# A change to a kernel

A Trainium2 kernel in raw Bass. Each change is traced through the code before it is run; then its result is given, and at the end why.

## The inputs

From the reference program:

~~~python
kernel_name = 'mk_gnn_preln_d4_gnn_r8_b3ed9d'
~~~

The reference program's inputs, by name, type and shape:

~~~text
x: float32 [6250, 128]
src: int32 [106250]
dst: int32 [106250]
edge_attr3_1x20: float32 [106250, 1, 20]
edge_weight: float32 [106250]
edge_weight1: float32 [106250, 1]
L0_gnn_W_in: float32 [128, 128]
L0_gnn_W_f1: float32 [20, 128]
L0_gnn_b_f1: float32 [128]
L0_gnn_W_f2: float32 [128, 128]
L0_gnn_b_f2: float32 [128]
L0_gnn_W_o1: float32 [128, 128]
L0_gnn_b_o1: float32 [128]
L0_gnn_W_o2: float32 [128, 128]
L0_gnn_b_o2: float32 [128]
L1_gnn_W: float32 [128, 128]
L1_gnn_a_src: float32 [128]
L1_gnn_a_dst: float32 [128]
L2_gnn_weight: float32 [128, 128]
L2_gnn_bias: float32 [128]
L3_gnn_W0: float32 [128, 128]
L3_gnn_b0: float32 [128]
L3_gnn_W1: float32 [128, 128]
L3_gnn_b1: float32 [128]
L3_gnn_prelu_w: float32 [128]
L3_gnn_mixing: float32 [3, 1]
~~~

## The kernel

This version passes the check below. Parts that the changes do not touch are left out, as marked.

~~~python
from contextlib import ExitStack
import numpy as np
import concourse.bass as bass
from concourse import mybir
F32 = mybir.dt.float32
BF16 = mybir.dt.bfloat16
I32 = mybir.dt.int32
ALU = mybir.AluOpType
ACT = mybir.ActivationFunctionType
AX = mybir.AxisListType
P = 128
D = 128
TILES = 8
CHUNK = P * TILES
# ... lines 15 to 32 left out
class Spot:
    def __init__(self, i, k):
        self.c = i * TURN + k
        self.r, self.use, self.k = k % ROWS, i * (TURN // ROWS) + k // ROWS, k % 2
# ... lines 37 to 39 left out
    def from_tile(self, t):
        return bass.ds(self.c * TILES + t, TILES - t)
    def column(self, t):
        return bass.ds(self.c * TILES + t, 1)
class Mix:
    def __init__(self, n, dense, loaded, stored, counts, chunks, before):
        self.n, self.dense, self.loaded, self.stored, self.counts = n, dense, loaded, stored, counts
        self.built, self.thin, self.chunks = dense - loaded, TILES - dense, chunks
        self.index = before.index + 1 if before else 0
        self.rows0 = before.rows0 + before.thin if before else 0
        self.made0 = before.made0 + before.built * chunks if before else 0
        self.spread0 = (before.spread0 + before.dense * chunks if before else 0) + 1
    def made(self, c, j):
        return c * self.built + (j + self.made0)
    def spread(self, c, t):
        return c * self.dense + (t + self.spread0)
    def applied(self, group):
        return group + self.index * (self.chunks // GROUP)
    def rows(self, use):
        return use * (16 * self.thin) + 16 * (self.rows0 * (self.chunks // ROWS))
# ... lines 60 to 64 left out
def build_program(nc, a, out):
    N, _ = a["x"].shape
    E_COLS = a["src"].shape[1]
# ... lines 68 to 86 left out
    PLANE = HIS * SEG
# ... lines 88 to 97 left out
    with ExitStack() as ctx:
# ... lines 99 to 116 left out
        ew = sb("ew", E_COLS)
# ... lines 118 to 122 left out
        S = [sb(f"S{k}", CHUNK) for k in range(2)]
# ... lines 124 to 126 left out
        dense = [arena[:, behind + 7 * CHUNK - 3 * PLANE:], arena[:, 0:3 * PLANE]]
        assert 3 * PLANE <= behind
        dloc = [sb(f"dloc{k}", TILES) for k in range(2)]
        ident = sb("ident", P)
        iota = sb("iota", P)
# ... lines 132 to 173 left out
        earlier = stage[:, 2 * CHUNK:3 * CHUNK]
# ... lines 175 to 210 left out
        psB = pb("psB", 1024)
# ... lines 212 to 215 left out
        iota_ps = psB[:, 512:512 + P]
# ... lines 217 to 258 left out
        l1 = sems("l1", "hot hist counted dloc onehot diag masked mx st old_row old_col t1 t2 pair top_diag edge toprow zde leak arg0 "
                        "arg decay_arg top_new ex ex_copied decay decay_copied scaled_rows weights nm nm_sb tr scaled added")
        lw = {n: sems(f"l{n}", "dloc onehot sums added") for n in (2, 3, 4)}
# ... lines 262 to 268 left out
        LOADS = [(t[:, :], what) for t, what in (
            (dst_i, a["dst"]), (src_i, a["src"]), (ew, a["ew"]), (cut, a["cut"]), (W["in"], a["w_in"]), (W["f2"], a["w_f2"]),
# ... lines 271 to 273 left out
        LOADS += [(rowb[n][:, :], what.to_broadcast([P, D])) for n, what in (
            ("bf2", a["b_f2"]), ("bo2", a["b_o2"]), ("asrc", a["a_src"]), ("adst", a["a_dst"]), ("gc", a["b_gc"]), ("b0", a["b_0"]),
            ("b1", a["b_1"]), ("slope", a["slope"]))]
        LOADS += [(mix[:, 0:MIX], a["mixing"].to_broadcast([P, MIX]))]
# ... lines 278 to 346 left out
        def tiles(ap, n=TILES):
            return ap.rearrange("p (t f) -> p t f", t=n)
        def over_tiles(ap):
            return ap.unsqueeze(1).to_broadcast([P, TILES, ap.shape[1]])
        def over_blocks(ap):
            return ap.unsqueeze(1).to_broadcast([P, BJ, ap.shape[1]])
        def along(ap, n):
            return ap.unsqueeze(2).to_broadcast([P, ap.shape[1], n])
        def slot(st):
            return st.k if st.w is None else 0
        def hot(st):
            return (S[0], S[1], big[3], big[4])[st.r if st.w is None else 0]
# ... lines 359 to 378 left out
        def dense_at(g, t, place):
            return dense[g][:, t * PLANE:(t + 1) * PLANE]\
# ... lines 381 to 383 left out
        def hots(m, b):
            return (lohots16[b], keyhots16[b]) if m.counts else (lohots[b], keyhots[b])
# ... lines 386 to 395 left out
        def _(sp):
            sp.dma_start(tiles(X[:, 0:FULL * D], FULL),
# ... lines 398 to 405 left out
            def write_table(n):
                def one(j):
                    reached(sp, nd[n]["rows"], j + 1)
                    sp.dma_start(tables[n][bass.ds(j * BW, BW), :].rearrange("(b p) f -> p b f", p=P),
                                 tiles(stage[:, batch(j)], BJ)).then_inc(table_out, 16)
# ... lines 411 to 418 left out
            def load_edges(st):
# ... lines 420 to 422 left out
                sp.dma_start(src_row[st.r], a["src_row"][:, bass.ds(st.c * CHUNK, CHUNK)]
                             .to_broadcast([P, CHUNK])).then_inc(rows_at[st.r], 16)
                sp.dma_start(attr[st.r][0:RBF, :], a["attr"][:, bass.ds(st.c * CHUNK, CHUNK)]).then_inc(rows_at[st.r], 16)
                sp.dma_start(dst_row[st.r], a["dst_row"][:, bass.ds(st.c * CHUNK, CHUNK)]
                             .to_broadcast([P, CHUNK])).then_inc(rows_at[st.r], 16)
# ... lines 428 to 437 left out
            for q in range(SUMS):
                sp.dma_start(sums_dram[q].rearrange("(p n) f -> p (n f)", p=P).rearrange("p (k z) -> p k z", k=16),
                             zeros.unsqueeze(1).to_broadcast([P, 16, ACC // 16])).then_inc(sums_clear, 16)
# ... lines 441 to 445 left out
            for j in range(NJ):
                if j >= 2:
                    reached(sp, nd[1]["tr"], j - 1)
                for q in range(SUMS):
                    sp.dma_start(tiles(sums_at[j % 2][q], BJ), sums_dram[q][j * BW:(j + 1) * BW, :]
                                 .rearrange("(b p) f -> p b f", p=P)).then_inc(sums_in[j % 2], 16)
            sp.wait_ge(pro["scores"], 1)
            sp.dma_start(tables[1][0:NPAD, :].rearrange("(b p) f -> p b f", p=P),
                         tiles(stage[:, 0:BLOCKS * TW], BLOCKS)).then_inc(table_out, 16)
# ... lines 455 to 457 left out
            def load_thin_indices(n):
                m = mixes[n]
                def turn(i):
                    for k in range(TURN):
# ... lines 462 to 466 left out
                        sp.dma_start(idx[at.r][:, m.dense:TILES], a["src"][:, at.from_tile(m.dense)]).then_inc(midx[at.r], 16)
# ... lines 468 to 475 left out
            def store_adjacency(m, at):
                sp.wait_ge(mixed["kept"], m.made(at.group * GROUP + (GROUP - 1), m.built))
                sp.dma_start(adjacency_of(at.group), dense[at.g][:, 0:STORED * PLANE]).then_inc(adj_moved[at.g], 16)
            def load_adjacency(m, at):
# ... lines 480 to 484 left out
                sp.dma_start(dense[at.g][:, 0:STORED * PLANE], adjacency_of(at.group)).then_inc(adj_moved[at.g], 16)
# ... lines 486 to 493 left out
            for j in range(NJ):
                reached(sp, nd[5]["resid"], j + 1)
                last = min((j + 1) * BJ, FULL)
                sp.dma_start(out[j * BW:last * P, :].rearrange("(b p) f -> p b f", p=P),
                             tiles(X[:, j * BW:last * D], last - j * BJ)).then_inc(out_done, 16)
# ... lines 499 to 502 left out
        def _(pool):
            pool.memset(ident[:, :], 0.0).then_inc(pool_consts, 1)
            pool.memset(ones[:, :], 1.0).then_inc(pool_consts, 1)
            pool.iota(iota_i[:, :], pattern=[[1, P]], base=0, channel_multiplier=0).then_inc(pool_consts, 1)
            pool.iota(pidx_i[:, :], pattern=[[0, 1]], base=0, channel_multiplier=1).then_inc(pool_consts, 1)
            pool.iota(iotak_i, pattern=[[1, KEYS]], base=0, channel_multiplier=0).then_inc(pool_consts, 1)
# ... lines 509 to 529 left out
            def thin_gathers(n):
                m = mixes[n]
                def turn(i):
                    for k in range(TURN):
# ... lines 534 to 539 left out
                        for t in range(m.dense, TILES):
# ... lines 541 to 592 left out
        def _(act):
# ... lines 594 to 698 left out
            def output_ssp(j):
                reached(act, s["mm"], j + 1)
                batch_before(act, s["lhs"], j)
                ps = tiles(psA[:, :], 2)[:, :, 0:HALF]
                A.activation(tiles(t7, 2), ps, ACT.Abs, bias=bo1[:, 0:1]).then_inc(s["abs"].sem, 1)
                A.activation(tiles(h7, 2), ps, ACT.Relu, bias=bo1[:, 0:1]).then_inc(s["relu"].sem, 1)
# ... lines 705 to 779 left out
        def _(pe):
# ... lines 781 to 814 left out
            def window_rows(st):
# ... lines 816 to 818 left out
                for t in range(TILES):
                    half_bank = (psC, psD)[t // (TILES // 2)]
                    at = t % (TILES // 2) * D
                    ins = M.matmul(half_bank[:, at:at + D], S[st.k][:, t * P:(t + 1) * P], h_win[st.r][:, :],
# ... lines 823 to 909 left out
            def sums_turned(st):
# ... lines 911 to 913 left out
                M.matmul(psF[0:LOW, P:2 * P], nm_sb[:, D:D + 1].to_broadcast([P, LOW]), ident[:, :], start=True, stop=True)
# ... lines 915 to 920 left out
            def mixed_turn(n):
# ... lines 922 to 933 left out
                def gathered_sums(at, k):
# ... lines 935 to 938 left out
                    for t in range(m.dense, TILES):
                        ins = M.matmul((psD, psE)[at.k][:, 0:P], G[at.r][:, t * D:(t + 1) * D],
                                       S[at.k][:, t * P:(t + 1) * P], start=(t == m.dense), stop=(t == TILES - 1))
                    ins.then_inc(s["sums"], 1)
                def dense_sums(at, part):
# ... lines 944 to 950 left out
                    for h in range(part * BLOCKS // GROUP, (part + 1) * BLOCKS // GROUP):
                        ins = M.matmul(segments((psC, psF)[at.g][:, 0:m.dense * SEG], m.dense), stage[:, h * D:(h + 1) * D],
                                       segments(dense[at.g][:, 0:m.dense * PLANE], m.dense)[:, :, h * SEG:(h + 1) * SEG],
# ... lines 954 to 969 left out
            def weighted_pass(n):
                s = lw[n]
                def sums(st):
# ... lines 973 to 975 left out
                    for t in range(TILES):
                        ins = M.matmul(bank(st)[:, 0:P], G[st.r][:, t * D:(t + 1) * D],
                                       S[slot(st)][:, t * P:(t + 1) * P], start=(t == 0), stop=(t == TILES - 1))
# ... lines 979 to 989 left out
            ins.then_inc(nd[2]["counts"].sem, 1)
            for b in range(BLOCKS):
                ins = M.transpose(psD[:, 2 * b:2 * b + 2], degrow[:, b * P:(b + 1) * P], ident[LOW:LOW + 2, LOW:LOW + 2])
            ins.then_inc(nd[3]["counts"].sem, 1)
# ... lines 994 to 1005 left out
        def _(dve):
# ... lines 1007 to 1061 left out
            def local_dst(st, s):
                base = first[:, bass.ds(st.c, 1)] if st.w is None else wbase[:, bass.ds(st.w, 1)]
                V.tensor_scalar(dloc[slot(st)][:, :], dst[:, st.cols], base, None, ALU.subtract).then_inc(s["dloc"], 1)
            def onehot(st, s, reader, to, depth=2):
                ready(dve, s["dloc"], st)
                done_before(dve, reader, st, depth)
                V.tensor_tensor(tiles(to[:, :]), over_tiles(iota_ps), along(dloc[slot(st)][:, :], P),
                                ALU.is_equal).then_inc(s["onehot"], 1)
# ... lines 1070 to 1078 left out
            link(V.tensor_copy(iota[:, :], iota_i[:, :]))
# ... lines 1080 to 1083 left out
            V.tensor_scalar(tri[:, :], iota[:, :], pidx[:, 0:1], None, ALU.is_lt)
# ... lines 1085 to 1102 left out
            V.tensor_scalar(wbase[:, :], iota[:, 0:BLOCKS], float(P), None, ALU.mult)
# ... lines 1104 to 1108 left out
            for q, bank_ in enumerate((psC, psF)):
                V.tensor_copy(first[:, q * half_chunks:(q + 1) * half_chunks],
                              tiles(bank_[:, 0:E_COLS // 2], half_chunks)[:, :, 0])
                link(V.tensor_tensor(key[:, q * (E_COLS // 2):(q + 1) * (E_COLS // 2)],
                                     dst[:, q * (E_COLS // 2):(q + 1) * (E_COLS // 2)], bank_[:, 0:E_COLS // 2], ALU.subtract))
            link(V.tensor_tensor(tiles(far[0], CHUNKS), tiles(dst[:, :], CHUNKS), along(first[:, :], TILES),
# ... lines 1115 to 1141 left out
            def spread_window(st):
# ... lines 1143 to 1147 left out
                V.tensor_tensor(S[st.k][:, :], dst_row[st.r], node_ps.to_broadcast([P, CHUNK]),
                                ALU.is_equal).then_inc(l0["spread"], 1)
# ... lines 1150 to 1153 left out
            def same_source(st):
# ... lines 1155 to 1159 left out
                V.tensor_tensor(tiles(same[st.k]), tiles(src_row[st.r]), along(src_ps, P),
                                ALU.is_equal).then_inc(l0["same"], 1)
            def scatter_indices(st):
                done_before(dve, l0["away"], st, 1)
                for t in range(TILES):
                    at = bass.ds(st.c * TILES + t, 1)
                    ins = V.scalar_tensor_tensor(
                        out=earlier[:, t * P:(t + 1) * P], in0=src_row[st.r][:, t * P:(t + 1) * P],
                        scalar=srcf[:, at], in1=tri_ps, op0=ALU.is_equal, op1=ALU.mult,
# ... lines 1169 to 1171 left out
                V.tensor_scalar(dup["is"][:, :], dup["count"][:, :], 0.0, None, ALU.is_gt)
# ... lines 1173 to 1177 left out
                V.tensor_tensor(dup["is"][:, :], dup["to"][:, :], srcf[:, st.cols], ALU.add).then_inc(l0["to"], 1)
# ... lines 1179 to 1182 left out
                V.tensor_copy(idx[st.r][:, :], dup["is"][:, :]).then_inc(l0["idx"], 1)
# ... lines 1184 to 1188 left out
            def weighted_onehot(s, weight):
                def stage_(st):
                    local_dst(st, s)
                    ready(dve, s["dloc"], st)
                    done_before(dve, s["sums"], st, 2)
                    for t in range(TILES):
                        ins = V.tensor_scalar(S[slot(st)][:, t * P:(t + 1) * P], iota[:, :],
                                              dloc[slot(st)][:, t:t + 1], weight[:, bass.ds(st.c * TILES + t, 1)],
                                              ALU.is_equal, ALU.mult)
# ... lines 1198 to 1208 left out
            def node_1(j):
                reached(dve, s1["prod"], j + 1)
                V.tensor_tensor(tiles(w7, BJ), tiles(psB[:, 0:BW], BJ), over_blocks(rowb["bo2"][:, :]),
# ... lines 1212 to 1246 left out
            V.tensor_copy(iota_ps, iota[:, :])
            start_pass(1, "kept", [(den, 0.0)])
            def source_hots(st):
                done_before(dve, l1["hist"], st, 1)
                V.tensor_tensor(tiles(lohot[:, :]), over_tiles(iota_ps), along(srcl[:, st.cols], P), ALU.is_equal)
                V.tensor_tensor(tiles(hihot[:, :]), over_tiles(iota_ps[:, 0:BLOCKS]), along(srch[:, st.cols], BLOCKS),
                                ALU.is_equal).then_inc(l1["hot"], 1)
# ... lines 1254 to 1296 left out
            def exponents(st):
# ... lines 1298 to 1300 left out
                V.tensor_tensor(small["zde"][k][:, :], tiles(G[st.r][:, :])[:, :, ZS], e[:, :, 0],
# ... lines 1302 to 1311 left out
                                ALU.subtract).then_inc(l1["arg0"], 1)
                ready(dve, l1["arg0"], st)
                V.tensor_scalar(small["b"][k][:, :], small["zde"][k][:, :], 0.0, None, ALU.min).then_inc(l1["arg"], 1)
            def weights(st):
                ready(dve, l1["ex"], st)
                done_before(dve, l1["weights"], st, 1)
                V.tensor_copy(ex_ps, small["ex"][slot(st)][:, :]).then_inc(l1["ex_copied"], 1)
                ready(dve, l1["ex_copied"], st)
                if st.w is not None:
                    V.tensor_copy(tiles(weighted(st))[:, :, ZS:TW], tiles(G[st.r][:, :])[:, :, ZS:TW])
                V.tensor_tensor(tiles(weighted(st))[:, :, 0:D + 1], tiles(G[st.r][:, :])[:, :, 0:D + 1],
                                along(ex_ps, D + 1), ALU.mult).then_inc(l1["scaled_rows"], 1)
                ready(dve, l1["scaled_rows"], st)
                V.tensor_copy(tiles(weighted(st))[:, :, ZD], ew[:, st.cols]).then_inc(l1["weights"], 1)
            def merge(st):
                at = bass.ds(window(dve, st), P)
                ready(dve, l1["decay"], st)
                done_before(dve, l1["added"], st, 1)
                V.tensor_copy(decay_ps, decay[slot(st)][:, :]).then_inc(l1["decay_copied"], 1)
                ready(dve, l1["decay_copied"], st)
                V.tensor_tensor(tmp[0][:, :], acc[:, at], decay_ps, ALU.mult)
                V.tensor_tensor(tmp[1][0:LOW, :], den[0:LOW, at], decay_ps[0:LOW, :], ALU.mult).then_inc(l1["scaled"], 1)
                ready(dve, l1["scaled"], st)
                ready(dve, l1["tr"], st)
                V.tensor_tensor(acc[:, at], tmp[0][:, :], psF[:, 0:P], ALU.add)
                V.tensor_tensor(den[0:LOW, at], tmp[1][0:LOW, :], psF[0:LOW, P:2 * P], ALU.add)
                V.tensor_tensor(degrow[:, at], degrow[:, at], psF[LOW:LOW + 2, 2 * P:3 * P], ALU.add).then_inc(l1["added"], 1)
            walk(dve, general, l1["added"],
                 [(new_maxima, 1), (window_onehot, 0), (count_sources, 1), (exponents, 1), (source_hots, 0), (weights, 1),
                  (merge, 2), (largest, 0)],
                 [source_hots, count_sources], [window_onehot, largest, new_maxima, exponents, weights, merge], 2, credit=True)
            dve.wait_ge(l1["counted"], CHUNKS)
            dve.sem_inc(acc_ready, 1)
            def reciprocal_roots(n):
                links.base += 1
                V.memset(viol[:, 3:4], 0.0).then_inc(dve_link, 1)
                dve.wait_ge(dve_link, links.base)
                dve.sem_inc(nd[n]["deg"].sem, 1)
                reached(dve, nd[n]["root"], 1)
                link(V.reciprocal(dinv[:, :], degroot[:, :]))
            link(V.memset(deg[:, :], 1.0))
            link(V.tensor_scalar(deg[:, 0:BLOCKS], hist[:, :], 1.0, None, ALU.max))
            reciprocal_roots(2)
            s2 = nd[2]
            reached(dve, s2["counts"], 1)
            link(V.tensor_scalar(col["den"][:, :], psC[:, 0:BLOCKS], 1e-37, None, ALU.max))
            link(V.reciprocal(col["rden"][:, :], col["den"][:, :]))
            def node_2(j):
                reached(dve, s2["prod"], j + 1)
                V.tensor_tensor(tiles(t7, BJ), tiles(psB[:, 0:BW], BJ),
                                along(col["rden"][:, bass.ds(j * BJ, BJ)], D), ALU.mult).then_inc(s2["upd"].sem, 1)
                reached(dve, s2["upd"], j + 1)
                V.tensor_tensor(X[:, batch(j)], X[:, batch(j)], t7, ALU.add).then_inc(s2["resid"].sem, 1)
                reached(dve, s2["resid"], j + 1)
                block_stats(j).then_inc(s2["bn"].sem, 1)
            batches(dve, node_2)
            reached(dve, s2["bn"], NJ)
            norm_columns(2, dinv[:, 0:BLOCKS])
            reached(dve, s2["rows"], NJ)
            reached(dve, nd[3]["counts"], 1)
            V.tensor_copy(dcount[:, :], psD[:, 0:2 * BLOCKS])
            V.tensor_copy(srclo[:, :], srcl[:, :])
            start_pass(2, "resid bn", [(acc[:, :], 0.0), (iota_ps, iota[:, :])])
            def plain_onehot(s):
                def stage_(st):
                    local_dst(st, s)
                    onehot(st, s, s["sums"], S[slot(st)])
                return stage_
            def mixed_turns(n):
                m, s = mixes[n], lw[n]
                def dense_hot(at, k, j):
                    t, b = m.loaded + j, (k * m.built + j) % 2
                    lo, keys = hots(m, b)
                    if not (at.first and k * m.built + j < 2):
                        dve.wait_ge(mixed["counted"], m.made(at.c, j - 1))
                    if m.counts:
                        V.tensor_scalar(lo, iota16[:, :], srclo[:, at.column(t)], None, ALU.is_equal)
                    else:
                        V.tensor_scalar(lo, iota[:, :], srclo[:, at.column(t)], ew[:, at.column(t)], ALU.is_equal, ALU.mult)
                    V.tensor_scalar(keys, iotak[:, :], key[:, at.column(t)], None, ALU.is_equal).then_inc(mixed["made"], 1)
# ... lines 1392 to 1404 stand in the diff
                    dve.wait_ge(s["sums"], at.c + 1)
                    if not isinstance(at.c, int) or at.c > 0:
                        dve.wait_ge(s["added"], at.c)
                    if spread is not None:
                        dve.wait_ge(mixed["spread"], spread)
                    V.tensor_tensor(acc[:, to], acc[:, to], (psD, psE)[at.k][:, 0:P], ALU.add).then_inc(s["added"], 1)
                def add_dense(at, k, t, added):
                    to = bass.ds(clamped_node(at.c, t), SLOTS)
                    if k % GROUP == 0 and t == 0:
                        dve.wait_ge(mixed["applied"], m.applied(at.group + 1))
                    dve.wait_ge(mixed["spread"], m.spread(at.c, t))
                    dve.wait_ge(s["added"], added)
                    col = t * SEG + k % GROUP * SLOTS
                    V.tensor_tensor(acc[:, to], acc[:, to], (psC, psF)[at.g][:, col:col + SLOTS],
                                    ALU.add).then_inc(mixed["spread"], 1)
                def turn(i):
                    for k in range(TURN):
                        at = Spot(i, k)
                        for t in range(max(m.dense, m.built)):
                            if t < m.built:
                                dense_hot(at, k, t)
                            if t == max(m.built - 1, 0):
                                thin_onehot(at, k)
                            if not at.first:
                                add_dense(Spot(i - 1, k), k, t, at.c - 1)
                        if not (at.first and k == 0):
                            add_gathered(Spot(i, k - 1) if k else Spot(i - 1, TURN - 1),
                                         None if at.first else m.spread(at.c - TURN, m.dense))
                dve.sem_inc(mixed["spread"], 1)
                all_turns(dve, turn)
                end = CHUNKS // TURN - 1
                add_gathered(Spot(end, TURN - 1), m.spread(CHUNKS - TURN, 0))
                for k in range(TURN):
                    for t in range(m.dense):
                        add_dense(Spot(end, k), k, t, CHUNKS)
                dve.wait_ge(mixed["spread"], m.spread(CHUNKS, 0))
            def weighted_pass(n):
                s = lw[n]
                hot = plain_onehot(s) if mixes[n].counts else weighted_onehot(s, ew)
                def add(st):
                    add_sums(st, s)
                with dve.If(general > 0):
                    every_block(dve, s["added"], [], [hot, add], credit=True)
                with dve.Else():
                    mixed_turns(n)
                dve.sem_inc(acc_ready, 1)
            weighted_pass(2)
            s3 = nd[3]
            counts = dcount[:, :].rearrange("p (b o) -> p b o", o=2)
            V.tensor_scalar(deg[:, 0:BLOCKS], counts[:, :, 1], 1.0, None, ALU.max)
            link(V.tensor_scalar(deg[:, BLOCKS:2 * BLOCKS], counts[:, :, 0], 1.0, None, ALU.add))
            link(V.tensor_scalar(positive[:, :], deg[:, BLOCKS:2 * BLOCKS], 0.0, None, ALU.is_gt))
            link(V.tensor_scalar(deg[:, BLOCKS:2 * BLOCKS], deg[:, BLOCKS:2 * BLOCKS], 1e-30, None, ALU.max))
            reciprocal_roots(3)
            link(V.tensor_tensor(dinv[:, BLOCKS:2 * BLOCKS], dinv[:, BLOCKS:2 * BLOCKS], positive[:, :], ALU.mult))
            def scaled_and_biased(s, j, first_col, bias):
                reached(dve, s["prod"], j + 1)
                V.tensor_tensor(tiles(t7, BJ), tiles(psB[:, 0:BW], BJ),
                                along(dinv[:, bass.ds(j * BJ + first_col, BJ)], D), ALU.mult).then_inc(s["upd"].sem, 1)
                reached(dve, s["upd"], j + 1)
                V.tensor_tensor(tiles(t7, BJ), tiles(t7, BJ), over_blocks(bias[:, :]), ALU.add).then_inc(s["biased"].sem, 1)
                reached(dve, s["biased"], j + 1)
            def node_3(j):
                scaled_and_biased(s3, j, 0, rowb["gc"])
                V.scalar_tensor_tensor(out=X[:, batch(j)], in0=t7, scalar=0.0, in1=X[:, batch(j)], op0=ALU.max,
                                       op1=ALU.add).then_inc(s3["resid"].sem, 1)
                reached(dve, s3["resid"], j + 1)
                block_stats(j).then_inc(s3["bn"].sem, 1)
            batches(dve, node_3)
            reached(dve, s3["bn"], NJ)
            norm_columns(3, dinv[:, BLOCKS:2 * BLOCKS])
            def rows_to_stage(s):
                def body(j):
                    reached(dve, s["h"], j + 1)
                    V.tensor_copy(stage[:, batch(j)], h7).then_inc(s["rows"].sem, 1)
                return body
            batches(dve, rows_to_stage(s3))
            start_pass(3, "resid bn rows turned")
            weighted_pass(3)
            def prelu(s, j, bias):
                scaled_and_biased(s, j, BLOCKS, bias)
                V.scalar_tensor_tensor(out=tiles(u7, BJ), in0=tiles(t7, BJ), scalar=0.0,
# ... lines 1487 to 1493 left out
            def node_4(j):
                prelu(s4, j, rowb["b0"])
                batch_before(dve, s4["tr"], j)
                V.tensor_tensor(tiles(h7, BJ), tiles(t7, BJ), along(dinv[:, bass.ds(j * BJ + BLOCKS, BJ)], D),
# ... lines 1498 to 1508 left out
def kernel(**inputs):
# ... lines 1510 to 1524 left out
    column = lambda name: np.asarray(inputs[name]).reshape(-1, 1)
    whole = lambda name: np.asarray(inputs[name])
    arrays = {
        "src_row": edge_rows("src", 0), "dst_row": edge_rows("dst", NO_NODE),
        "x": whole("x"), "src": edges("src", 0), "dst": edges("dst", NO_NODE), "attr": attr,
        "ew": edges("edge_weight", 0), "cut": edges("edge_weight1", 0),
        "w_in": whole("L0_gnn_W_in"), "w_f1": whole("L0_gnn_W_f1"), "b_f1": row("L0_gnn_b_f1"),
        "w_f2": whole("L0_gnn_W_f2"), "b_f2": row("L0_gnn_b_f2"), "w_o1": whole("L0_gnn_W_o1"),
        "b_o1": column("L0_gnn_b_o1"), "w_o2": whole("L0_gnn_W_o2"), "b_o2": row("L0_gnn_b_o2"),
# ... lines 1534 to 1546 left out
~~~

## The check

Each version is built for the chip and then run in the instruction-level simulator with its race detector on. The run must end, and the outputs must be finite and agree with the reference within bounds. A version can fail by a data race, a semaphore race, a deadlock, NaN or inf, wrong values, a read of memory that it has not written, or a refusal by the build. The simulator fills memory that was never written with NaN and refuses most reads of bytes that still belong to an earlier tile.

## Change 1, to the kernel above

~~~diff
--- before.py
+++ after.py
@@ -1392,13 +1392,16 @@
                 def thin_onehot(at, k):
                     V.tensor_scalar(dloc[at.k][:, 0:m.thin], dst[:, at.from_tile(m.dense)], first[:, bass.ds(at.c, 1)], None,
                                     ALU.subtract).then_inc(s["dloc"], 1)
-                    dve.wait_ge(s["dloc"], at.c + 1)
+                    dve.wait_ge(s["dloc"], at.c + 1 if m.counts else at.c * 2 + 1)
                     if not (at.first and k < 2):
                         dve.wait_ge(s["sums"], at.c - 1)
-                    for t in range(m.dense, TILES):
-                        weight = () if m.counts else (ew[:, at.column(t)], ALU.is_equal, ALU.mult)
-                        ins = V.tensor_scalar(S[at.k][:, t * P:(t + 1) * P], iota[:, :],
-                                              dloc[at.k][:, t - m.dense:t - m.dense + 1], *(weight or (None, ALU.is_equal)))
+                    thin = tiles(S[at.k][:, m.dense * P:], m.thin)
+                    ins = V.tensor_tensor(thin, iota[:, :].unsqueeze(1).to_broadcast([P, m.thin, P]),
+                                          along(dloc[at.k][:, 0:m.thin], P), ALU.is_equal)
+                    if not m.counts:
+                        ins.then_inc(s["dloc"], 1)
+                        dve.wait_ge(s["dloc"], at.c * 2 + 2)
+                        ins = V.tensor_tensor(thin, thin, along(ew[:, at.from_tile(m.dense)], P), ALU.mult)
                     ins.then_inc(s["onehot"], 1)
                 def add_gathered(at, spread):
                     to = bass.ds(clamped_node(at.c), P)
~~~

### Trace

1. The hunk, line by line.
 - The wait after the `dloc` subtraction becomes `at.c + 1 if m.counts else at.c * 2 + 1`.
 - The loop of `m.thin` instructions `V.tensor_scalar` becomes one `V.tensor_tensor` with `ALU.is_equal`, over the view `thin` of `S[at.k]`, with broadcast views of `iota` and `dloc[at.k]`.
 - Without `m.counts`, that instruction also increments `s["dloc"]`. A wait for `at.c * 2 + 2` follows, then a second `tensor_tensor` multiplies `thin` in place by `ew` columns.
 - The last instruction still increments `s["onehot"]` by one. No PSUM bank and no new buffer is touched.

2. Semaphore arithmetic with `m.counts` false. Per chunk, `s["dloc"]` now gets one increment from the subtraction and one from the comparison.
 - Chunk 0: subtraction gives 1, wait 0*2+1 = 1; comparison gives 2, wait 2.
 - Chunk 1: 3 with wait 3, then 4 with wait 4.
 - A middle chunk 10: it starts from 20, waits 21, then 22.
 - Last chunk, C-1: it starts from 2C-2, waits 2C-1, then 2C.

 Each increment is waited for before the next one is issued, so no wait can be met by a different increment. With `m.counts` true the comparison carries only the `onehot` increment, so chunk c sees c+1, matching `at.c + 1`.

3. Could another path use the same `s["dloc"]` with the old count? `lw` makes separate semaphores for n = 2, 3, 4. The printed other user in a pass is `weighted_pass`'s `every_block` through `local_dst`, which sits under `dve.If(general > 0)`; `mixed_turns(n)` sits under `dve.Else()`. Only one arm runs, and the `dloc` counts of the two arms therefore never mix. The printed tail of the pass waits on `mixed["spread"]`, not on `dloc`. PE's printed code contains no wait on it either. Closed on the printed lines.

4. Is `at.c * 2 + 1` a legal wait value when `at.c` depends on a loop register? `Spot` builds `i * TURN + k`, and `m.made` already forms `c * self.built + (...)` and hands it to `dve.wait_ge(mixed["counted"], ...)`. Scaling by an integer and adding a constant is the same kind of expression. The conditional is on `m.counts`, a Python attribute already tested by `if m.counts:` while building.

5. Shapes. `S[k]` is `sb(f"S{k}", CHUNK)`, 1024 columns. The slice `m.dense * P:` leaves 1024 - 128*dense = 128*(8 - dense), and `self.thin = TILES - dense`. As an example, dense = 5 gives 384 columns viewed as [128, 3, 128]. `iota` is [128, 128], unsqueezed and broadcast to [P, thin, P], the pattern that `over_tiles` forms with `TILES`. `along(dloc[at.k][:, 0:m.thin], P)` is [P, thin, 128]. `along(ew[:, at.from_tile(m.dense)], P)` has `TILES - t` = thin columns, hence the same shape. A dynamic slice through `along` also occurs in `along(srcl[:, st.cols], P)`. All three-dimensional shapes agree.

6. Does each block receive its former values? Before, block t compared `iota` with `dloc[..., t - m.dense]` and scaled by `ew` column `c*TILES + t`. Now inner block j = t - dense compares with dloc column j and scales with column `c*TILES + dense + j`, which is the same column. For c = 3, dense = 5, t = 6: dloc column 1 and `ew` column 30 in both versions. Equality gives 0 or 1, and the product with `ew` is the same number as the fused form gave. Output columns run from dense*P to 1023, the same footprint, so any unseen neighbour of those bytes meets no wider write.

7. Operand legality. `S`, `iota`, `dloc` and `ew` come from `sb(...)`. The Trainium skill's VectorE page warns about two SBUF tensor inputs that start in different quadrants; all four are sliced with `[:, ...]`, whole-partition operands starting at partition 0, so both new instructions keep one start quadrant. `is_equal` and `mult` in `tensor_tensor` with stride-zero inputs already occur in `source_hots` and `weights`. Broadcast steps are on inputs only; the output names each element once.

8. In-place multiply: does it read stale comparison results? The skill's VectorE page says the pipeline drain does not make a same-engine read after write safe without a semaphore. Here the comparison has `ins.then_inc(s["dloc"], 1)` and DVE executes `dve.wait_ge(s["dloc"], at.c * 2 + 2)` before the product, and by step 2 only the comparison's completion can supply that value. Could the overlap of output and input go wrong? The page's two-port hazard concerns partial overlap in single-source operations; `tensor_tensor` has no two-port mode, and input and output here name the same element at the same position. Closed.

9. The read of `dloc` by the comparison: the subtraction's increment is awaited first, at 2c+1 or c+1. The values cover columns 0 to thin-1, exactly those read.

10. Is S overwritten while PE still reads it? The wait `dve.wait_ge(s["sums"], at.c - 1)` still precedes the first write. For chunk 2 it requires `sums` = 1, so chunk 0's matmuls on `S[0]` are done; for chunk 11 it requires 10, which covers chunk 9 on `S[1]`. Chunks 0 and 1 are exempt, as first users within this pass. Earlier use of S in another pass concerns the unchanged footprint, and the first-write position is unchanged.

 Could PE see the unweighted intermediate? `onehot` is incremented only on the final `ins`, which is the product when weights apply. One increment per chunk is preserved. The PE wait itself is among the lines left out, but its producer count is as before.

11. Is `dloc[at.k]` rewritten while a comparison two chunks back reads it? With weights, chunk c-2 waited for its own comparison. With counts, turn c-1 runs `add_gathered` for chunk c-2, which waits `s["sums"] >= at.c + 1` = c-1 before chunk c starts. The gathered matmuls read the S blocks that comparison made, so its completion lies behind `sums`, given the PE's unseen wait on `onehot`. Closed to that extent.

12. Could the extra wait deadlock? It depends only on the DVE comparison already issued, and that comparison needs no later instruction. The old `sums` wait keeps its place, so no new cross-engine edge arises. `iota` and `ew` were read by the replaced instructions too, so neither needs a new producer.

13. Weighing: no fault follows from the printed lines. The riskiest access is the in-place product on `thin`, closed by `dve.wait_ge(s["dloc"], at.c * 2 + 2)` with the doubled count in the first wait. The remaining doubt is an unseen consumer of `dloc`. The forecast is that the version passes.

Verdict before the run: it passes the check (chance of passing: 92 in 100).

### Result

The version passed the check. It also gave the right result on a Trainium2 chip.

## Why change 1 passed

A near version failed with a data race:

~~~text
PsumBankConflict: PSUM bank conflict (core 0): DVE READ(psB) and the earlier PE WRITE(psB) both use PSUM bank 3, partitions 0-31, and nothing orders them: the earlier instruction is PE instruction #7792 and engine DVE is only synchronized with PE instructions through #7790.
Prior Instruction I-8148 :  PE Matmult out=[dt.float32@psB_set+512:[[1024, 128], [1, 300]]] in=[dt.bfloat16@early_set+2012:[[3328, 128], [1, 300]], dt.bfloat16@early_set+256:[[3328, 128], [1, 128]]] start_tensor_calc=True stop_tensor_calc=True tile_size=(128, 128) tile_position=(0, 0)  update:S[mixed_counted]++1
[cut]
~~~

From that version to this one:

~~~diff
--- before.py
+++ after.py
@@ -1397,5 +1397,5 @@
                         dve.wait_ge(s["sums"], at.c - 1)
                     thin = tiles(S[at.k][:, m.dense * P:], m.thin)
-                    ins = V.tensor_tensor(thin, iota_ps.unsqueeze(1).to_broadcast([P, m.thin, P]),
+                    ins = V.tensor_tensor(thin, iota[:, :].unsqueeze(1).to_broadcast([P, m.thin, P]),
                                           along(dloc[at.k][:, 0:m.thin], P), ALU.is_equal)
                     if not m.counts:
~~~

The place most easily broken is where the merged comparison gets its index row. This version reads `iota[:, :].unsqueeze(1)`, and `iota = sb("iota", P)` lies in SBUF. The near version differs only in reading `iota_ps`, which is `psB[:, 512:512 + P]`.

Its run stopped on `DVE READ(psB)` against a `PE WRITE(psB)` in bank 3, partitions 0-31. The printed matmul writes 300 columns at `psB_set+512` and increments `mixed_counted`; the message names this pair. It is the counting of the dense hots that `dense_hot` issues on DVE just before `thin_onehot`. The only printed wait there, `dve.wait_ge(mixed["counted"], m.made(at.c, j - 1))`, trails the newest hots, which fits DVE being synchronized only through #7790 while the write is #7792. Likely those 300 columns also cover the 128 of `iota_ps`.

The deciding rule is in the message, and the Trainium skill's PSUM page says the same: two engines need ordering per bank and quadrant. Reading SBUF leaves no PSUM operand in either new instruction.

The in-place product is sound as well: `dve.wait_ge(s["dloc"], at.c * 2 + 2)` separates it from the comparison, as the VectorE page requires for a same-engine read after write.

The trace in hindsight. The forecast was right. Steps 2 and 8 rightly closed the in-place product: chunk c ends at 2c + 2, and only the comparison supplies that last increment. Steps 1 and 7 placed every operand in SBUF, which is what avoids the near version's fault, but the trace never asked why `iota` and not `iota_ps`, and it ranked the in-place product as the riskiest access. Step 11 rested on PE's left-out wait on `onehot`, step 10 named that wait as left out, and step 13 left open an unseen user of `dloc`. The simulator pass settles these doubts for the checked run; the chip run shows a right result there.

To carry over. When per-tile VectorE instructions are merged into one that takes a broadcast constant, check whether that constant lies in SBUF or in a PSUM bank that PE still writes, and which wait orders the two.
